# A change to a kernel

A Trainium2 kernel in raw Bass. Each change is traced through the code before it is run; then its result is given, and at the end why.

## The inputs

The reference program's inputs, by name, type and shape:

~~~text
x: float32 [64, 256, 256]
ctx_1024: float32 [64, 77, 256]
L0_attn_Wq: float32 [256, 256]
L0_attn_Wk: float32 [256, 256]
L0_attn_Wv: float32 [256, 256]
L0_xattn_wq: float32 [256, 256]
L0_xattn_bq: float32 [256]
L0_xattn_wk: float32 [256, 256]
L0_xattn_bk: float32 [256]
L0_xattn_wv: float32 [256, 256]
L0_xattn_bv: float32 [256]
L0_xattn_wo: float32 [256, 256]
L0_xattn_bo: float32 [256]
L0_ffn_w_gate: float32 [1024, 256]
L0_ffn_w_up: float32 [1024, 256]
L0_ffn_w_down: float32 [256, 1024]
L1_attn_qkv_w: float32 [768, 256]
L1_attn_qkv_b: float32 [768]
L1_attn_proj_w: float32 [256, 256]
L1_attn_proj_b: float32 [256]
L1_ffn_Wq: float32 [256, 256]
L1_ffn_bq: float32 [256]
L1_ffn_Wk: float32 [256, 256]
L1_ffn_bk: float32 [256]
L1_ffn_Wv: float32 [256, 256]
L1_ffn_bv: float32 [256]
L1_ffn_Wp: float32 [256, 256]
L1_ffn_bp: float32 [256]
L1_ffn_Wr: float32 [15, 256]
L1_ffn_br: float32 [15]
L1_ffn_Ws: float32 [2, 256]
L1_ffn_bs: float32 [2]
L1_ffn_temperature: float32 [16, 1, 1]
L1_ffn_query_embedding: float32 [16, 1, 16]
~~~

## The kernel

This version passes the check below. Parts that the changes do not touch are left out, as marked.

~~~python
from contextlib import ExitStack
import concourse.bass as bass
import numpy as np
from concourse import mybir
ALU = mybir.AluOpType
ACT = mybir.ActivationFunctionType
AX = mybir.AxisListType
F32 = mybir.dt.float32
BF16 = mybir.dt.bfloat16
P = 128
D = 256
S = 256
C = 77
H = 16
HD = D // H
FC = D // P
QT = S // P
# ... lines 18 to 31 left out
KEYS = {"A1": S, "A2": C, "A3": S, "A4": S}
# ... lines 33 to 78 left out
    p = [("core", att, s, p) for p in range(core_steps(att))]
# ... lines 80 to 82 left out
def after_core(att, s):
    steps = [("norm", att, s, 0), ("norm", att, s, 1)]
    if att == "A4":
        steps += [("oT", att, s), ("gate", att, s), ("oproj", att, s)]
    elif att != "A1":
        steps += [("oT", att, s), ("oproj", att, s)]
    return steps + [("ln", att, s)]
def mlp(s):
    f = ("F", s)
    return [("fq",) + f, ("xqT",) + f, ("gu",) + f + (0, 0), ("gu",) + f + (0, 1), ("hq",) + f + (0,),
            ("gu",) + f + (1, 0), ("gu",) + f + (1, 1), ("hT",) + f + (0,), ("hq",) + f + (1,),
            ("hT",) + f + (1,), ("down",) + f, ("ln",) + f]
def entry(phase, s):
    if phase == "A":
        return before_core("A1", s) + [("fetch", "A", s)] + core("A1", s) + after_core("A1", s) + [("store", "A1", s)]
    if phase == "B":
        q2, k2, v2, *rest2 = before_core("A2", s)
        return ([k2, v2, ("xT", "B", s), q2] + rest2 + core("A2", s) + after_core("A2", s) + mlp(s)
                + [("store", "F", s)])
    if phase == "C":
        return ([("xT", "C", s)] + before_core("A3", s) + [("fetch", "C", s)] + core("A3", s) + after_core("A3", s)
                + [("store", "A3", s), ("xT", "A3", s), ("dist", "A3", s), ("store", "D", s)])
    return ([("path", "E", s), ("expand", "E", s), ("ln", "E", s), ("xT", "E", s)] + before_core("A4", s) + core("A4", s)
            + after_core("A4", s) + [("store", "A4", s)])
def last_use(phase, s):
    return {"A": ("v", "A1", s), "B": ("norm", "A2", s, 0), "C": ("norm", "A3", s, 0),
            "D": ("expand", "E", s)}[phase]
ORDER = {
    "A": ("000031110002030102003011333211010111221201211312230221212210002023312202200133231233131322"
# ... lines 112 to 123 stand in the diff
    late = [load] + chain[cut:] if used < cut else chain[cut:used + 1] + [load] + chain[used + 1:]
    return late + chain[:cut]
def orders(phase):
    streams = range(STREAMS[phase])
    turns = [iter(turn_of(phase, s)) for s in streams]
    body = [next(turns[int(digit)]) for digit in ORDER[phase]]
    assert len(body) == sum(len(turn_of(phase, s)) for s in streams)
    ahead = {step for s in streams for step in entry(phase, s)[:AHEAD[phase][s]]}
    before = [("load", phase, s) for s in streams] + [step for step in body if step in ahead]
    after = [step for step in body if step not in ahead and step[0] != "load"]
# ... lines 134 to 143 stand in the diff
    return []
def signals(step):
    kind, att = step[0], step[1]
    if kind in ("load", "store", "fetch"):
        return []
    token_q = att in ("A3", "A4")
    queries, keys = ["q_rounded", "q_ready"], ["k_rounded", "k_ready"]
    return {
# ... lines 152 to 154 left out
        "rot": ["pool_step", "rotated", "dve_step", "k_rotated"] if att == "A3" else ["squared", "norms2"] + ["pool_step"] * 3
# ... lines 156 to 159 left out
        "shift": ["q_shifted"] * 2,
        "core": ["scores_ready", "probs_ready"] * 4,
        "pv": ["weighted"],
        "take": ["out_taken"],
# ... lines 164 to 170 stand in the diff
        "fq": ["dve_step"] * 8 + ["xq_ready"],
        "xqT": ["xqT_ready"],
        "gu": ["tanh_ready", "gated", "hid_ready"],
        "hq": ["dve_step"] * 6 + ["hq_ready"],
        "hT": ["hqT_ready"],
        "down": ["down_taken"],
        "dist": ["pool_step", "squares_ready", "dist_ready"],
        "path": ["dve_step", "path_ready"],
        "expand": ["x4_used"],
    }[kind]
def emptied_by(use):
    kind = use[0]
    if kind == "pv":
# ... lines 184 to 189 stand in the diff
    if kind == "gu":
        return "gated" if use[-1] == "gate" else "hid_ready"
    if kind == "q":
        return "q_tokens" if att in ("A3", "A4") else "q_ready"
    if kind == "k":
        return "q_tokens" if att == "A3" else "k_ready"
# ... lines 196 to 202 stand in the diff
        self.line = line
        self.at, self.total, self.bank, self.banks = {}, {x: 0 for x in SIGNALS}, {}, [0] * BANKS
        self.turn, self.freed, self.core_before, self.group, self.freed_by = [], {}, {}, {}, {}
        latest, seen_steps, in_bank, cores = {}, {}, [None] * BANKS, []
        uses = 0
        for n, step in enumerate(line):
# ... lines 209 to 212 left out
            for x in signals(step):
                self.total[x] += 1
                self.at[n, x, seen.get(x, 0)] = self.at[n, x, -1] = self.total[x]
                seen[x] = seen.get(x, 0) + 1
            for use in bank_uses(step):
                b = uses % BANKS
                uses += 1
                self.banks[b] += step[0] != "pv"
                self.bank[n, use] = (b, self.banks[b])
                self.freed[n, use] = in_bank[b]
                in_bank[b] = (n, use)
            if step[0] == "core":
                self.group[n] = len(cores) % GROUPS
                self.core_before[n] = cores[-1] if cores else None
                if len(cores) >= GROUPS:
                    _, att, s, p = line[cores[-GROUPS]]
                    self.freed_by[n] = ("pv", att, s, octet_of(att, p))
                cores.append(n)
def build(nc, nb, io, out):
    stack = ExitStack()
    with stack:
        def sem(name):
            return stack.enter_context(nc.semaphore(name))
        def sb(name, shape, dt=F32, where=stack):
            return where.enter_context(nc.sbuf_tensor(name, shape, dt))
# ... lines 238 to 243 left out
        x_loaded = [sem(f"x_loaded{s}") for s in range(STREAMS["A"])]
        ctx_loaded = [sem(f"ctx_loaded{s}") for s in range(STREAMS["C"])]
        tokens_stored = {p: [sem(f"tokens_stored_{p}{s}") for s in range(STREAMS[p])] for p in PASSES}
        dist_stored = [sem(f"dist_stored{s}") for s in range(STREAMS["C"])]
# ... lines 248 to 253 left out
        found_ready, turn_ready, answer_ready = sem("found_ready"), sem("turn_ready"), sem("answer_ready")
        pj = [stack.enter_context(nc.psum_tensor(f"pj{i}", [P, HALF], F32)) for i in range(BANKS)]
        st = [stack.enter_context(nc.psum_tensor(f"st{i}", [P, HALF], F32)) for i in range(4)]
        x_dram = {p: nc.dram_tensor(f"x_{p}_scratch", [nb, P, QT * D], F32, kind="Internal").ap() for p in "ABC"}
# ... lines 258 to 264 stand in the diff
        wg, wu = sb("wg", [P, FC, HID], BF16), sb("wu", [P, FC, HID], BF16)
        wd = sb("wd", [P, HC, D], BF16)
        wq_inv = sb("wq_inv", [P, 3])
        ones_b = sb("ones_b", [P, S], BF16)
        ident, ident_b = sb("ident", [P, P]), sb("ident_b", [P, P], BF16)
        mask = sb("mask", [P, 4])
        rope_cos, rope_sin = sb("rope_cos", [P, QT, HD]), sb("rope_sin", [P, QT, HD])
        neg_half = sb("neg_half", [P, S])
        ones = sb("ones", [P, S])
        power = sb("power", [P, QT * H])
        twice = sb("twice", [P, S])
        def mask_col(i, n=P):
            return mask[0:n, i:i + 1]
        with ExitStack() as setup:
            wf = [sb(f"wf{i}", [P, 2048], F32, setup) for i in range(3)]
            wt = sb("wt", [P, 2048], F32, setup)
            small = sb("setup_small", [P, 16], F32, setup)
# ... lines 282 to 289 stand in the diff
                      (ident[:], io["ident"]), (mask[:], io["mask"]),
                      (rope_cos[:].rearrange("p t d -> p (t d)"), io["rope_cos"]),
                      (rope_sin[:].rearrange("p t d -> p (t d)"), io["rope_sin"])]
            @block.sync
            def _(sp):
                for dst, src in loads:
                    sp.dma_start(dst, src).then_inc(consts_loaded, 16)
# ... lines 297 to 309 left out
            def _(act):
                act.wait_ge(consts_loaded, 16 * len(loads))
# ... lines 312 to 317 left out
            def _(dve):
# ... lines 319 to 325 left out
                link(dve.tensor_tensor_scan(twice[:], ones[:], wt[:, 0:S], -2.0, ALU.mult, ALU.add))
                dve.wait_ge(consts_loaded, 16 * len(loads))
                for i in range(3):
                    link(dve.tensor_reduce(small[:, i:i + 1], wf[i][:], AX.X, ALU.add,
# ... lines 330 to 334 left out
                for i, q in enumerate((wg, wu, wd)):
                    flat = q[:].rearrange("p a b -> p (a b)")
                    link(dve.tensor_scalar(wt[:], wf[i][:], small[:, 6 + i:7 + i], MAGIC, ALU.mult, ALU.add))
# ... lines 338 to 342 left out
                link(dve.tensor_tensor(temp_sp[:], spx[:, 3, :], spx[:, 2, :], ALU.add))
                link(dve.tensor_tensor(qe_sp[:], qe_sp[:], temp_sp[:].unsqueeze(2).to_broadcast([P, H, HD]),
                                       ALU.mult))
        class Tiles:
            def __init__(self, phase, where):
                def each(name, shape, dt=F32):
                    return [sb(f"{phase}{name}_{s}", shape, dt, where) for s in range(STREAMS[phase])]
                def views(of, pattern, **sizes):
                    return [t[:].rearrange(pattern, **sizes) for t in of]
# ... lines 352 to 358 stand in the diff
                keys, nt = KEYS[att], tiles_of(att)
                self.x0, self.x = each("x0", [P, QT, D]), each("x", [P, QT, D])
                self.ke = [each(f"k{e}", [P, FC, keys]) for e in range(2)]
                self.qe2 = each("q", [P, 2, FC, S])
                self.qe = [part(self.qe2, e) for e in range(2)]
                self.kb = each("kb", [P, FC, keys], BF16)
                self.qb = [each(f"qb{e}", [P, FC, S], BF16) for e in range(2)]
                self.vv = each("v", [P, nt, H, VW])
                self.mp = each("mp", [P, QT, FC, P])
                self.rc = each("rc", [P, QT, H])
                self.stats, self.mv = each("stats", [P, QT, 6]), each("mv", [P, QT, 2])
                self.ve, self.rstd = each("ve", [P, QT, 2]), each("rstd", [P, QT, 2])
                self.pr = [[sb(f"{phase}pr{i}_{g}", [P, QT, S], F32, where) for g in range(4)] for i in range(GROUPS)]
                if phase == "A":
                    self.x0T, self.outT, self.at = each("x0T", [P, FC, S]), each("outT", [P, H // 4, S]), each("at", [P, QT, D])
                    self.res = self.at
                else:
                    self.xT, self.res = each("xT", [P, FC, S]), each("res", [P, QT, D])
                if phase == "B":
                    self.outT, self.at, self.atT = each("outT", [P, H // 4, S]), each("at", [P, QT, D]), each("atT", [P, FC, S])
                    self.ctxT = each("ctxT", [P, FC, C])
                    self.xq, self.xqT = each("xq", [P, QT, D], BF16), each("xqT", [P, FC, S], BF16)
# ... lines 381 to 383 left out
                    self.xq_f = self.at
                    self.hqT = [t[:].rearrange("p g n -> p (g n)").bitcast(BF16).rearrange(
                        "p (t j n) -> p t j n", t=QT, j=HC) for t in self.outT]
                if phase in "CD":
                    self.qk, self.qr = each("qk", [P, 2, QT, D]), each("qr", [P, 2, QT, D])
                    self.outT = views(self.qk, "p i t d -> p (i t) d")
                    self.at, self.atT = part(self.qr, 0), part(self.qr, 1)
                if phase == "C":
                    self.ctxT, self.csq, self.dist = each("ctxT", [P, FC, C]), each("csq", [P, FC, C]), each("dist", [C, S])
                    self.xsq, self.r2, self.r3 = self.qe[0], self.res, self.ke[0]
                if phase == "D":
                    self.path, self.ctx = each("path", [C, S]), each("ctx", [C, D])
                    self.ends = each("ends", [C, 2])
                    self.sq = views(part(self.qk, 1), "p t (h d) -> p (t h) d", h=H)
                    self.nrm = each("nrm", [P, 2, QT, H])
                    self.lg, self.ex = each("lg", [P, QT, H + 1]), each("ex", [P, QT, H + 1])
                    self.top, self.gs = each("top", [P, QT, 8]), each("gs", [P, 16, QT])
        def segment(phase, tiles, line, base, where):
            counts = Counts(line)
            att, w, row, split = PASSES[phase][0], tiles.w, tiles.row, tiles.split
            x0, x, vv, kb, qb, mp, outT = tiles.x0, tiles.x, tiles.vv, tiles.kb, tiles.qb, tiles.mp, tiles.outT
            rc, at, res, stats, mv = tiles.rc, tiles.at, tiles.res, tiles.stats, tiles.mv
            ve, rstd, pr, ke, qe = tiles.ve, tiles.rstd, tiles.pr, tiles.ke, tiles.qe
            if phase == "A":
                x0T = tiles.x0T
            else:
                xT, atT = tiles.xT, tiles.atT
            if phase == "B":
                ctxT, xq, xqT, hq, qsc = tiles.ctxT, tiles.xq, tiles.xqT, tiles.hq, tiles.qsc
                th, hid, xq_f, hqT = tiles.th, tiles.hid, tiles.xq_f, tiles.hqT
            if phase in "CD":
                qk, qr = tiles.qk, tiles.qr
# ... lines 416 to 421 stand in the diff
            class Clock:
                def __init__(self, eng):
                    self.eng, self.n, self.step, self.turn, self.latest, self.seen = eng, None, None, None, {}, {}
# ... lines 425 to 427 left out
                def wait(self, name, step, nth=-1):
                    if step in self.latest:
                        self.eng.wait_ge(sems[name], base[name] + counts.at[self.latest[step], name, nth])
                def tell(self, ins, name, step):
                    n = self.seen.get(name, 0)
                    assert step == self.step and (self.n, name, n) in counts.at, (name, step, n)
                    self.seen[name] = n + 1
                    ins.then_inc(sems[name], 1)
                def link(self, ins, name):
                    n = self.seen.get(name, 0)
# ... lines 438 to 444 stand in the diff
                    self.eng.wait_ge(bank_full[b], base["bank"][b] + k)
                def wait_bank_free(self, use):
                    before = counts.freed[self.n, use]
                    if before is not None:
                        name, step, nth = emptied_by(before[1])
                        self.wait(name, step, nth)
                def filled(self, ins, use):
                    ins.then_inc(bank_full[counts.bank[self.n, use][0]], 1)
                def stored(self, semaphore):
                    if self.turn > 0:
                        self.eng.wait_ge(semaphore, 16 * self.turn)
            def walk(eng, do):
# ... lines 457 to 462 left out
            def rotate(eng, dst, src, tmp, link, tell):
                dst, src, tmp = (t.rearrange("p t (h d) -> p t h d", h=H) for t in (dst, src, tmp))
                cos = rope_cos[:].unsqueeze(2).to_broadcast([P, QT, H, HD])
                sin = rope_sin[:].unsqueeze(2).to_broadcast([P, QT, H, HD])
                eng.tensor_tensor(dst, src, cos, ALU.mult)
                eng.tensor_tensor(tmp[:, :, :, 0::2], src[:, :, :, 1::2], sin[:, :, :, 0::2], ALU.mult)
                link(eng.tensor_tensor(tmp[:, :, :, 1::2], src[:, :, :, 0::2], sin[:, :, :, 1::2], ALU.mult))
                tell(eng.tensor_tensor(dst, dst, tmp, ALU.add))
            @block.sync
            def _(sp):
# ... lines 473 to 475 left out
                def do(ck, step):
                    kind, what, s = step[:3]
                    b = ck.turn * STREAMS[phase] + s
                    if kind == "load":
                        tokens = x0[s][:].rearrange("p a b -> p (a b)")
                        if phase == "A":
                            ck.wait("v_ready", ("v", "A1", s))
                            moves = [(x0T[s][:].rearrange("p a b -> p (a b)"), io["xT"])]
                        elif phase == "B":
                            ck.wait("base_ready", ("norm", "A2", s, 0))
                            moves = [(ctxT[s][:].rearrange("p a b -> p (a b)"), io["ctxT"]), (tokens, x_dram["A"])]
                        elif phase == "C":
                            ck.wait("base_ready", ("norm", "A3", s, 0))
                            moves = [(tokens, x_dram["B"])]
                        else:
                            ck.wait("x4_used", ("expand", "E", s))
                            moves = [(ctx[s][:], io["ctx"]), (tokens, x_dram["C"])]
                            for i in range(2):
                                part = turns_dram[b:b + 1, i:i + C] if isinstance(b, int) else turns_dram[bass.ds(b, 1), i:i + C]
                                sp.dma_start(ends[s][:, i:i + 1].unsqueeze(1), part.rearrange("o (p n) -> p o n", n=1)).then_inc(
                                    inputs_loaded[phase][s], 16)
                        for dst, src in moves:
                            sp.dma_start(dst.unsqueeze(1), one(src, b)).then_inc(inputs_loaded[phase][s], 16)
                    elif kind == "fetch" and what == "A":
                        ck.wait("x_used", ("norm", "A1", s, 1))
                        sp.dma_start(x0[s][:].rearrange("p a b -> p (a b)").unsqueeze(1),
                                     one(io["x"], b)).then_inc(x_loaded[s], 16)
                    elif kind == "fetch":
                        ck.wait("dist_ready", ("dist", "A3", s))
                        sp.dma_start(ctxT[s][:].rearrange("p a b -> p (a b)").unsqueeze(1),
                                     one(io["ctxT"], b)).then_inc(ctx_loaded[s], 16)
                    elif what == "D":
                        ck.wait("dist_ready", ("dist", "A3", s))
                        sp.dma_start(one(dist_dram, b), dist[s][:].unsqueeze(1)).then_inc(dist_stored[s], 16)
                    else:
                        ck.wait("x_ready", ("ln", what, s))
                        sp.dma_start(one(x_dram[phase], b),
                                     x[s][:].rearrange("p a b -> p (a b)").unsqueeze(1)).then_inc(
# ... lines 514 to 520 left out
            def _(pe):
# ... lines 522 to 550 left out
                def scores(ck, step):
# ... lines 552 to 555 left out
                    ck.wait("q_shifted", ("shift", att, s, c), nth=e)
                    heads = core_heads(att, p)
                    for i, (k, n) in enumerate(key_tiles(att)):
                        for bank, half, h in heads:
                            c, p0, e = place(h)
                            if i == 0 and half == 0 and counts.core_before[ck.n] is not None:
                                ck.wait("probs_ready", line[counts.core_before[ck.n]], nth=bank)
                            at = max(i, half) * S
# ... lines 564 to 567 left out
                def weighted_values(ck, step):
# ... lines 569 to 574 left out
                    for quad in (2 * octet, 2 * octet + 1):
                        for i, (k, n) in enumerate(tiles_):
                            for h in range(4 * quad, 4 * quad + 4):
                                r, at = 32 * (h % 4), quad % 2 * S
# ... lines 579 to 583 left out
                def do(ck, step):
                    kind, att, s = step[:3]
                    if kind in ("q", "k", "v"):
                        if att == "A1":
                            src = x0T[s]
                            if kind == "q":
                                loaded(ck, step, 1)
                        elif att == "A2" and kind != "q":
                            src = ctxT[s]
                            if kind == "k":
                                loaded(ck, step, 2)
                        else:
                            src = xT[s]
# ... lines 597 to 600 left out
                        if kind == "v" or att == "A3" or (att == "A4" and kind == "q"):
                            tiles = key_tiles(att) if kind != "q" else [(0, P), (P, P)]
# ... lines 603 to 611 left out
                    elif kind == "max":
# ... lines 613 to 620 left out
                        for hh in range(len(heads[0])):
                            for t in range(QT):
                                for i in range(2):
# ... lines 624 to 628 left out
                                    if (hh, t) == (len(heads[i]) - 1, QT - 1):
                                        ck.filled(ins, step + (i,))
                    elif kind == "shift":
# ... lines 632 to 636 left out
                        ck.filled(ins, step)
                    elif kind == "core":
                        scores(ck, step)
                    elif kind == "pv":
                        weighted_values(ck, step)
                    elif kind == "norm":
# ... lines 643 to 646 left out
                        for g in range(H // 4):
                            ins = pe.transpose(ck.bank(step)[:, g * P:(g + 1) * P], outT[s][:, g, t * P:(t + 1) * P],
                                               ident[:])
                        ck.filled(ins, step)
# ... lines 651 to 659 stand in the diff
                            turn(ck, step, x0[s][:], ident[:])
                        elif att == "C":
                            loaded(ck, step, 1)
                            turn(ck, step, x0[s][:], ident[:])
# ... lines 664 to 669 left out
                    elif kind == "gu":
# ... lines 671 to 673 left out
                        for name, wt_ in (("gate", wg), ("up", wu)):
                            use = step + (name,)
                            ck.wait_bank_free(use)
                            for f in range(FC):
                                ins = pe.matmul(ck.bank(use)[:], xqT[s][:, f, t * P:(t + 1) * P],
                                                wt_[:, f, half * HALF:(half + 1) * HALF],
                                                start=(f == 0), stop=(f == FC - 1))
                            ck.filled(ins, use)
                    elif kind == "hT":
# ... lines 683 to 688 left out
                        ck.filled(ins, step)
                    elif kind == "down":
# ... lines 691 to 696 left out
                        ck.filled(ins, step)
                    elif kind == "dist":
# ... lines 699 to 702 left out
                        for i, (lhs, rhs) in enumerate(((ctxT[s][:, 0, :], xT[s][:, 0, :]), (ctxT[s][:, 1, :], xT[s][:, 1, :]),
                                                        (neg_half[:, 0:C], xsq[s][:, 0, :]), (csq[s][:, 0, :], neg_half[:]))):
                            ins = pe.matmul(ck.bank(step)[0:C, 0:S], lhs, rhs, start=(i == 0), stop=(i == 3))
                        ck.filled(ins, step)
                    elif kind == "expand":
                        ck.wait("path_ready", ("path", "E", s))
                        ck.wait_bank_free(step)
                        for t in range(QT):
                            ins = pe.matmul(ck.bank(step)[:, t * D:(t + 1) * D], path[s][:, t * P:(t + 1) * P],
                                            ctx[s][:], start=True, stop=True)
# ... lines 713 to 725 stand in the diff
                def put_queries(ck, step, att):
                    s = step[2]
                    ck.wait_bank_full(step)
                    bank = ck.bank(step)[:].rearrange("p (c n) -> p c n", c=FC)
                    for dst, signal in ((qb, "q_rounded"), (qe, "q_ready")):
                        for e in range(2):
                            ins = act.activation(dst[e][s][:], bank, ACT.Copy, scale=mask_col(e))
                        ck.tell(ins, signal, step)
                def put_keys(ck, step, att):
# ... lines 735 to 737 left out
                    bank = ck.bank(step)[:].rearrange("p (c n) -> p c n", c=FC)
                    ck.tell(act.activation(kb[s][:, :, 0:n], bank[:, :, 0:n], ACT.Copy), "k_rounded", step)
# ... lines 740 to 743 left out
                def do(ck, step):
# ... lines 745 to 749 left out
                    elif kind == "core":
# ... lines 751 to 753 left out
                        for bank, half, h in core_heads(att, step[3])[-4:]:
                            ck.wait("scores_ready", step, nth=bank)
# ... lines 756 to 758 left out
                    elif kind == "take":
                        octet = step[3]
                        ck.wait("weighted", ("pv", att, s, octet))
                        ins = act.activation(outT[s][:, 2 * octet:2 * octet + 2].rearrange("p a b -> p (a b)"),
                                             ck.bank(("pv", att, s, octet))[:],
                                             ACT.Copy)
                        ck.tell(ins, "out_taken", step)
                    elif kind in ("xT", "oT"):
                        dst, name = (xT[s], "xT_ready") if kind == "xT" else (atT[s], "attnT_ready")
                        ck.wait_bank_full(step)
                        ins = act.activation(dst[:].rearrange("p a b -> p (a b)"), ck.bank(step)[:], ACT.Copy)
                        ck.tell(ins, name, step)
                    elif kind == "xqT":
                        ck.wait_bank_full(step)
                        ins = act.activation(xqT[s][:].rearrange("p a b -> p (a b)"),
                                             ck.bank(step)[:].bitcast(BF16)[:, 0:FC * S], ACT.Copy)
                        ck.tell(ins, "xqT_ready", step)
                    elif kind == "gu":
                        t, half = step[3:]
                        use = step + ("gate",)
                        ck.wait_bank_full(use)
                        ins = act.activation(th[s][:, half, :], ck.bank(use)[:], ACT.Tanh, scale=qsc[s][:, t, 4:5])
                        ck.tell(ins, "tanh_ready", step)
                    elif kind == "hT":
                        t = step[3]
                        ck.wait_bank_full(step)
                        ins = act.activation(hqT[s][:, t].rearrange("p a b -> p (a b)"),
# ... lines 786 to 791 stand in the diff
                    else:
                        return
                walk(act, do)
            @block.gpsimd
            def _(pool):
                def link(ck, ins):
                    ck.link(ins, "pool_step")
                def do(ck, step):
# ... lines 800 to 804 left out
                    elif kind == "rot" and att == "A4":
                        ck.wait("q_tokens", ("q", att, s))
                        src = qk[s][:, 0].rearrange("p t (h d) -> p (t h) d", h=H)
                        dst = qr[s][:, 0].rearrange("p t (h d) -> p (t h) d", h=H)
                        ck.tell(pool.tensor_tensor(sq[s][:], src, src, ALU.mult), "squared", step)
# ... lines 810 to 812 left out
                        link(ck, pool.tensor_tensor(nrm[s][:, 0], nrm[s][:, 1],
                                                    temp_sp[:].unsqueeze(1).to_broadcast([P, QT, H]), ALU.mult))
                        link(ck, pool.tensor_tensor(
                            dst, src, nrm[s][:, 0].rearrange("p t h -> p (t h)").unsqueeze(2)
                            .to_broadcast([P, QT * H, HD]), ALU.mult))
                        qr4 = qr[s][:, 0].rearrange("p t (h d) -> p t (h d)", h=H)
                        emb = qe_sp[:].rearrange("p h d -> p (h d)").unsqueeze(1).to_broadcast([P, QT, D])
                        ck.tell(pool.tensor_tensor(qr4, qr4, emb, ALU.add), "rotated", step)
# ... lines 821 to 828 left out
                        ck.tell(pool.tensor_tensor(res[s][:], (x if att == "A4" else x0)[s][:], bias, ALU.add),
                                "base_ready", step)
# ... lines 831 to 853 left out
            def _(dve):
                def link(ck, ins):
                    ck.link(ins, "dve_step")
                def do(ck, step):
# ... lines 858 to 873 left out
                    elif kind == "v":
                        ck.wait_bank_full(step)
                        tiles = key_tiles(att)
                        n, nt = tiles[0][1], len(tiles)
                        src = ck.bank(step)[0:n, 0:nt * D].rearrange("p (t h d) -> p t h d", t=nt, h=H)
# ... lines 879 to 885 left out
                    elif kind == "max":
                        for i, heads in enumerate(max_heads(att, step[3])):
# ... lines 888 to 891 left out
                            src = ck.bank(step + (i,))[:].rearrange("p (h t n) -> p t h n", h=m, t=QT)[:, :, :, 0:KEYS[att]]
                            ins = dve.tensor_reduce(dst, src, AX.X, ALU.max, negate=True)
                            ck.tell(ins, "max_done", step)
                    elif kind == "shift":
                        ck.wait_bank_full(step)
                        ck.wait("q_ready", ("q" if att in ("A1", "A2") else "qT", att, s))
                        for e in range(2):
                            queries = qe[e][s][:, step[3], :]
                            ins = dve.scalar_tensor_tensor(out=queries, in0=ck.bank(step)[:, 0:S], scalar=mask_col(2 + e),
                                                           in1=queries, op0=ALU.mult, op1=ALU.add)
                            ck.tell(ins, "q_shifted", step)
                    elif kind == "norm":
# ... lines 904 to 907 left out
                        o = ck.bank(step)[:].rearrange("p (h w) -> p h w", h=H)
                        link(ck, dve.reciprocal(rc[s][:, t, :].unsqueeze(2), o[:, :, HD:HD + 1]))
                        ins = dve.tensor_tensor(at[s][:, t].rearrange("p (h d) -> p h d", h=H), o[:, :, 0:HD],
                                                rc[s][:, t, :].unsqueeze(2).to_broadcast([P, H, HD]), ALU.mult)
                        ck.tell(ins, "normed", step)
                        if att == "A1" and t == 1:
                            dve.wait_ge(x_loaded[s], 16 * (ck.turn + 1))
# ... lines 915 to 928 stand in the diff
                        dve.wait_ge(inputs_loaded[phase][s], 16 * 4 * (ck.turn + 1))
                        link(ck, dve.tensor_scalar(path[s][:], twice[0:C, :], ends[s][:, 1:2], None, ALU.is_le))
                        ck.tell(dve.scalar_tensor_tensor(out=path[s][:], in0=twice[0:C, :], scalar=ends[s][:, 0:1],
                                                         in1=path[s][:], op0=ALU.is_ge, op1=ALU.mult), "path_ready", step)
                    elif kind == "expand":
                        ck.wait_bank_full(step)
                        ck.wait("x_ready", ("ln", "A4", s))
                        ins = dve.tensor_tensor(res[s][:], ck.bank(step)[:].rearrange("p (t d) -> p t d", t=QT),
                                                x0[s][:], ALU.add)
                        ck.tell(ins, "x4_used", step)
                    elif kind == "down":
                        ck.wait_bank_full(step)
                        bank = ck.bank(step)[:].rearrange("p (t d) -> p t d", t=QT)
                        for t in range(QT):
                            ins = dve.scalar_tensor_tensor(out=res[s][:, t], in0=bank[:, t], scalar=qsc[s][:, t, 10:11],
                                                           in1=x[s][:, t], op0=ALU.mult, op1=ALU.add)
                        ck.tell(ins, "down_taken", step)
                        ck.wait("down_taken", step)
                    elif kind == "ln":
                        if att == "A1":
                            ck.wait("x_used", ("norm", att, s, 1))
                        if att == "E":
                            ck.wait("x4_used", ("expand", att, s))
                        if att in ("A2", "A3", "A4"):
                            ck.wait("proj_taken", ("oproj", att, s))
                        for t in range(QT):
                            ins = dve.bn_stats(stats[s][:, t, :], res[s][:, t, :])
# ... lines 956 to 976 left out
                    elif kind == "gu":
# ... lines 978 to 982 left out
                        ins = dve.scalar_tensor_tensor(out=hid[s][:, half], in0=th[s][:, half], scalar=1.0,
                                                       in1=ck.bank(g)[:], op0=ALU.add, op1=ALU.mult)
# ... lines 985 to 989 left out
                    elif kind == "hq":
                        t = step[3]
                        q = qsc[s][:, t]
                        ck.wait("hid_ready", ("gu", att, s, t, 1))
# ... lines 994 to 1000 left out
                        link(ck, dve.tensor_scalar(flat, flat, q[:, 11:12], MAGIC, ALU.mult, ALU.add))
# ... lines 1002 to 1005 left out
                    elif kind == "dist":
                        ck.wait_bank_full(step)
                        ck.stored(dist_stored[s])
# ... lines 1009 to 1019 stand in the diff
                        link(ck, dve.tensor_reduce(gs[s][:, 1, :].unsqueeze(2), lg[s][:, :, nr:H + 1], AX.X, ALU.max))
                        dve.tensor_tensor(lg[s][:, :, 0:nr], lg[s][:, :, 0:nr],
                                          gs[s][:, 0, :].unsqueeze(2).to_broadcast([P, QT, nr]), ALU.subtract)
                        ck.tell(dve.tensor_tensor(lg[s][:, :, nr:H + 1], lg[s][:, :, nr:H + 1],
                                                    gs[s][:, 1, :].unsqueeze(2).to_broadcast([P, QT, 2]), ALU.subtract),
                                  "logits_ready", step)
                        ck.wait("exps_ready", step)
# ... lines 1027 to 1029 left out
                        dve.tensor_reduce(gs[s][:, 2, :].unsqueeze(2), ex[s][:, :, 0:nr], AX.X, ALU.add)
                        link(ck, dve.tensor_reduce(gs[s][:, 3, :].unsqueeze(2), ex[s][:, :, nr:H + 1], AX.X, ALU.add))
                        dve.tensor_reduce(gs[s][:, 4, :].unsqueeze(2), top[s][:, :, 0:ROUTED], AX.X, ALU.add)
                        dve.reciprocal(gs[s][:, 5, :], gs[s][:, 2, :])
                        link(ck, dve.reciprocal(gs[s][:, 6, :], gs[s][:, 3, :]))
                        e0, e1 = (ex[s][:, :, nr + i:nr + i + 1].rearrange("p t o -> p (t o)") for i in range(2))
                        dve.tensor_tensor(gs[s][:, 7, :], e0, gs[s][:, 6, :], ALU.mult)
                        dve.tensor_tensor(gs[s][:, 8, :], e1, gs[s][:, 6, :], ALU.mult)
                        link(ck, dve.tensor_tensor(gs[s][:, 9, :], gs[s][:, 4, :], gs[s][:, 5, :], ALU.mult))
                        dve.tensor_tensor(gs[s][:, 10, :], gs[s][:, 7, :], gs[s][:, 8, :], ALU.add)
                        link(ck, dve.tensor_tensor(gs[s][:, 11, :], gs[s][:, 8, :], gs[s][:, 9, :], ALU.mult))
                        dve.tensor_scalar(gs[s][:, 12, :], gs[s][:, 11, :], 2.0 * ROUTED, None, ALU.mult)
                        link(ck, dve.tensor_tensor(gs[s][:, 13, :], gs[s][:, 7, :], gs[s][:, 10, :], ALU.mult))
                        link(ck, dve.tensor_scalar(gs[s][:, 14, :], gs[s][:, 13, :], 2.0, None, ALU.mult))
                        link(ck, dve.tensor_tensor(gs[s][:, 15, :], gs[s][:, 14, :], gs[s][:, 12, :], ALU.add))
# ... lines 1045 to 1052 left out
        def run(phase):
            before, body, after, ahead = orders(phase)
            line = before + body * (nb // STREAMS[phase] - 1) + after
            with ExitStack() as where:
                tiles = Tiles(phase, where)
                with nc.Block() as fixed:
                    @fixed.sync
                    def _(sp):
# ... lines 1061 to 1066 stand in the diff
                        sp.wait_ge(weights_loaded, weights[0])
                    @fixed.vector
                    def _(dve):
                        for s in range(STREAMS[phase]):
                            dve.memset(tiles.mp[s][:], 0.0)
                            dve.memset(tiles.vv[s][:, :, :, HD:HD + 1], 1.0)
                            dve.memset(tiles.vv[s][:, :, :, HD + 1:VW], 0.0)
                        if tiles.split:
                            dve.wait_ge(weights_loaded, weights[0])
                        for n, out3 in tiles.split.items():
                            high, low, rest = (tiles.split_part[i][:] for i in range(3))
                            link_split(dve, dve.tensor_copy(high, tiles.row[n][:]))
                            link_split(dve, dve.tensor_tensor(rest, tiles.row[n][:], high, ALU.subtract))
                            link_split(dve, dve.tensor_scalar(out3[:], high, ident[:, 0:1], None, ALU.mult))
                            for i in (1, 2):
                                link_split(dve, dve.tensor_copy(low, rest))
                                link_split(dve, dve.tensor_tensor(rest, rest, low, ALU.subtract))
                                link_split(dve, dve.scalar_tensor_tensor(out=out3[:], in0=low, scalar=ident[:, i:i + 1],
                                                                         in1=out3[:], op0=ALU.mult, op1=ALU.add))
                counts = Counts(line)
                with ExitStack() as blocks:
                    segment(phase, tiles, line, base, blocks)
# ... lines 1089 to 1091 left out
        run("A")
        run("B")
        run("C")
        with ExitStack() as where:
# ... lines 1096 to 1121 left out
            def _(act):
# ... lines 1123 to 1129 left out
                for t in range(SLOTS):
                    if t > 0:
                        act.wait_ge(row_ready, t)
                    act.activation(cost[nb:P, t + 1, 0:1], cost[0:nb, t, W:W + 1], ACT.Copy).then_inc(seam_ready, 1)
                    if t + PART < SLOTS:
                        root(t + PART)
                for t in reversed(range(1, SLOTS)):
                    act.wait_ge(turn_ready, SLOTS - t)
                    act.activation(found[0:nb, W:W + 1], turn[nb:P, t:t + 1], ACT.Copy).then_inc(answer_ready, 1)
# ... lines 1139 to 1146 left out
            def _(dve):
# ... lines 1148 to 1156 left out
                for t in range(SLOTS):
# ... lines 1158 to 1162 left out
                    dve.tensor_tensor_scan(here[:, 1:W + 1], low, here[:, 1:W + 1], here[:, 0:1],
                                           ALU.min, ALU.add).then_inc(row_ready, 1)
# ... lines 1165 to 1205 left out
    g.update(w_gate=chunked(a["L0_ffn_w_gate"].T), w_up=chunked(a["L0_ffn_w_up"].T),
             w_down=chunked(a["L0_ffn_w_down"].T))
    g.update(A2_bq=a["L0_xattn_bq"], A2_bk=a["L0_xattn_bk"], A4_bk=a["L1_ffn_bk"], A2_bv=a["L0_xattn_bv"], A2_bo=a["L0_xattn_bo"], A3_bq=qkv_b[0:D], A3_bk=qkv_b[D:2 * D],
             A3_bv=qkv_b[2 * D:3 * D], A3_bo=a["L1_attn_proj_b"], A4_bq=a["L1_ffn_bq"], A4_bv=a["L1_ffn_bv"],
             A4_bo=a["L1_ffn_bp"])
# ... lines 1211 to 1224 left out
def program(nc, arrays, square, nb):
    io = {n: nc.dram_tensor(f"in_{n}", v.shape, mybir.dt.from_np(v.dtype), kind="ExternalInput").ap()
# ... lines 1227 to 1240 left out
~~~

## The check

Each version is built for the chip and then run in the instruction-level simulator with its race detector on. The run must end, and the outputs must be finite and agree with the reference within bounds. A version can fail by a data race, a semaphore race, a deadlock, NaN or inf, wrong values, a read of memory that it has not written, or a refusal by the build. The simulator fills memory that was never written with NaN and refuses most reads of bytes that still belong to an earlier tile.

## Change 1, to the kernel above

~~~diff
--- before.py
+++ after.py
@@ -112,12 +112,12 @@
           "303133122203303333"),
     "B": ("303232331303231030120310322321303033312131331212320130213111122013221223021132020133002211"
           "03230210203310200012131202230101001022032012010101"),
-    "C": ("230030000310101100102132100111311001031213121123302212122202011320222310333223332102032012"
-          "130233231312023013313322302331002220103232013203101310"),
-    "D": ("221203033331301300230103201333220332132301122131023220000213212232121101013312121211310210"
-          "13210122310212003000130233102210100013001323323203"),
+    "C": ("331000033303002311021020103223303010330233030013000202213012312101013001231220011133311103"
+          "131202121211230231122211021222031233221201323302321223"),
+    "D": ("313103031222312013032332201220211213102323222301330313121210122113201111223221303210011301"
+          "02020011000031102303001303210302232300133331002302"),
 }
-AHEAD = {"A": (8, 4, 1, 0), "B": (21, 21, 30, 32), "C": (13, 6, 7, 1), "D": (28, 33, 6, 14)}
+AHEAD = {"A": (8, 4, 1, 0), "B": (21, 21, 30, 32), "C": (33, 33, 28, 13), "D": (32, 33, 10, 21)}
 def turn_of(phase, s):
     chain, cut, load = entry(phase, s), AHEAD[phase][s], ("load", phase, s)
     used = chain.index(last_use(phase, s))
@@ -134,10 +134,12 @@
     return before, body, after, ahead
 def bank_uses(step):
     kind = step[0]
+    if step[:2] == ("oproj", "A4"):
+        return []
     if kind in ("q", "k", "v", "qT", "kT", "shift", "xT", "oT", "oproj", "xqT", "hT", "down",
-                "norm", "dist", "expand", "gate", "pv"):
+                "norm", "dist", "expand", "pv"):
         return [step]
-    if kind == "max":
+    if kind == "max" or kind == "gate":
         return [step + (0,), step + (1,)]
     if kind == "gu":
         return [step + ("gate",), step + ("up",)]
@@ -164,7 +166,7 @@
         "norm": ["dve_step", "normed"] + ["x_used"] * (att == "A1" and step[-1] == 1)
         + ["base_ready"] * (att != "A1" and step[-1] == 0),
         "oT": ["attnT_ready"],
-        "gate": ["logits_taken", "dve_step", "logits_ready", "exps_ready"] + ["dve_step"] * 7,
+        "gate": ["proj_copied"] * 2 + ["logits_taken"] * 2 + ["dve_step", "logits_ready", "exps_ready"] + ["dve_step"] * 7,
         "oproj": ["proj_taken"],
         "ln": ["dve_step", "var_ready", "pool_step", "pool_step", "x_ready"],
         "xT": ["xT_ready"],
@@ -184,6 +186,8 @@
         return "out_taken", ("take",) + use[1:], -1
     if kind == "max":
         return "max_done", use[:-1], use[-1]
+    if kind == "gate":
+        return "proj_copied", use[:-1], use[-1]
     return emptied_name(use), use[:-1] if kind == "gu" else use, -1
 def emptied_name(use):
     kind, att = use[0], use[1]
@@ -196,7 +200,7 @@
     return {"v": "v_ready", "qT": "q_ready", "kT": "k_ready", "shift": "q_shifted", "xT": "xT_ready",
             "norm": "normed", "oT": "attnT_ready", "oproj": "proj_taken", "xqT": "xqT_ready",
             "hT": "hqT_ready", "down": "down_taken", "dist": "dist_ready", "expand": "x4_used",
-            "gate": "logits_taken"}[kind]
+            }[kind]
 SIGNALS = sorted({x for p in PASSES for step in entry(p, 0) for x in signals(step)})
 class Counts:
     def __init__(self, line):
@@ -258,7 +262,6 @@
         x_dram["D"] = out
         dist_dram = nc.dram_tensor("dist_scratch", [nb, C, S], F32, kind="Internal").ap()
         turns_dram = nc.dram_tensor("turns_scratch", [nb, SLOTS], F32, kind="Internal").ap()
-        gate_w = sb("gate_w", [P, FC, H + 1])
         gate_b = sb("gate_b", [P, H + 1])
         temp_sp = sb("temp_sp", [P, H])
         qe_sp = sb("qe_sp", [P, H, HD])
@@ -282,8 +285,7 @@
             spx = sb("spx", [P, 4, H], F32, setup)
             block = setup.enter_context(nc.Block())
             loads = [(wf[0][:], io["w_gate"]), (wf[1][:], io["w_up"]), (wf[2][:], io["w_down"])]
-            loads += [(gate_w[:].rearrange("p a b -> p (a b)"), io["gate_w"]),
-                      (gate_b[:], io["gate_b"][None, :].partition_broadcast(P).rearrange("p o d -> p (o d)")),
+            loads += [(gate_b[:], io["gate_b"][None, :].partition_broadcast(P).rearrange("p o d -> p (o d)")),
                       (temp_sp[:], io["temperature"][None, :].partition_broadcast(P).rearrange("p o d -> p (o d)")),
                       (qe_sp[:].rearrange("p h d -> p (h d)"),
                        io["query_embedding"][None, :].partition_broadcast(P).rearrange("p o d -> p (o d)")),
@@ -352,7 +354,8 @@
                 def part(of, i):
                     return [t[:, i] for t in of]
                 att = PASSES[phase][0]
-                self.w = {n: sb(n, [P, FC, D], F32, where) for n in io["square_weights"] if n.startswith(att)}
+                self.w = {n: sb(n, [P, FC, D], F32, where) for n in io["square_weights"] if n.startswith(att) and n != "A4_wo"}
+                self.proj_gate = sb("proj_gate", [P, FC, D + H + 1], F32, where) if phase == "D" else None
                 self.row = {n: sb(n, [P, D], F32, where) for n in ALL_BIASES if n.startswith(att)}
                 self.split = {n: sb(n + "_split", [P, D], BF16, where) for n in SPLIT_BIASES if n.startswith(att)}
                 self.split_part = [sb(f"{phase}split{i}", [P, D], BF16 if i < 2 else F32, where) for i in range(3)] if self.split else []
@@ -416,6 +419,7 @@
             if phase == "C":
                 ctxT, csq, xsq, dist, r2, r3 = tiles.ctxT, tiles.csq, tiles.xsq, tiles.dist, tiles.r2, tiles.r3
             if phase == "D":
+                proj_gate = tiles.proj_gate
                 path, ctx, ends, sq, nrm = tiles.path, tiles.ctx, tiles.ends, tiles.sq, tiles.nrm
                 lg, ex, top, gs = tiles.lg, tiles.ex, tiles.top, tiles.gs
             block = where.enter_context(nc.Block())
@@ -438,7 +442,7 @@
                     self.tell(ins, name, self.step)
                     self.wait(name, self.step, nth=n)
                 def bank(self, use):
-                    step = use[:-1] if use[0] in ("gu", "max") else use
+                    step = use[:-1] if use[0] in ("gu", "max", "gate") else use
                     return pj[counts.bank[self.latest[step], use][0]]
                 def wait_bank_full(self, use):
                     b, k = counts.bank[self.n, use]
@@ -651,9 +655,8 @@
                     elif kind == "oT":
                         ck.wait("normed", ("norm", att, s, 1))
                         turn(ck, step, at[s][:], ident[:])
-                    elif kind == "oproj":
-                        if att != "A4":
-                            ck.wait("attnT_ready", ("oT", att, s))
+                    elif kind == "oproj" and att != "A4":
+                        ck.wait("attnT_ready", ("oT", att, s))
                         tokens(ck, step, w[f"{att}_wo"], atT[s], [(0, P), (P, P)])
                     elif kind == "xT":
                         if att == "B":
@@ -713,13 +716,12 @@
                         ck.filled(ins, step)
                     elif kind == "gate":
                         ck.wait("attnT_ready", ("oT", att, s))
-                        ck.wait_bank_free(step)
                         for t in range(QT):
+                            ck.wait_bank_free(step + (t,))
                             for f in range(FC):
-                                ins = pe.matmul(ck.bank(step)[:, t * (H + 1):(t + 1) * (H + 1)],
-                                                atT[s][:, f, t * P:(t + 1) * P], gate_w[:, f, :],
-                                                start=(f == 0), stop=(f == FC - 1))
-                        ck.filled(ins, step)
+                                ins = pe.matmul(ck.bank(step + (t,))[:, 0:D + H + 1], atT[s][:, f, t * P:(t + 1) * P],
+                                                proj_gate[:, f, :], start=(f == 0), stop=(f == FC - 1))
+                            ck.filled(ins, step + (t,))
                 walk(pe, do)
             @block.scalar
             def _(act):
@@ -786,6 +788,10 @@
                                              ck.bank(step)[:].bitcast(BF16), ACT.Copy)
                         ck.tell(ins, "hqT_ready", step)
                     elif kind == "gate":
+                        for t in range(QT):
+                            ck.wait_bank_full(step + (t,))
+                            ck.wait("logits_taken", step, nth=t)
+                            ck.tell(act.activation(at[s][:, t], ck.bank(step + (t,))[:, 0:D], ACT.Copy), "proj_copied", step)
                         ck.wait("logits_ready", step)
                         ins = act.activation(ex[s][:], lg[s][:], ACT.Exp)
                         ck.tell(ins, "exps_ready", step)
@@ -915,14 +921,15 @@
                             ck.wait("normed", step)
                             ck.tell(dve.tensor_tensor(res[s][:], x0[s][:], at[s][:], ALU.add), "x_used", step)
                     elif kind == "oproj":
-                        ck.wait_bank_full(step)
-                        bank = ck.bank(step)[:].rearrange("p (t d) -> p t d", t=QT)
                         ck.wait("base_ready", ("norm", att, s, 0))
                         if att == "A4":
+                            ck.wait("proj_copied", ("gate", att, s))
                             for t in range(QT):
-                                ins = dve.scalar_tensor_tensor(out=res[s][:, t], in0=bank[:, t], scalar=gs[s][:, 15, t:t + 1],
+                                ins = dve.scalar_tensor_tensor(out=res[s][:, t], in0=at[s][:, t], scalar=gs[s][:, 15, t:t + 1],
                                                                in1=res[s][:, t], op0=ALU.mult, op1=ALU.add)
                         else:
+                            ck.wait_bank_full(step)
+                            bank = ck.bank(step)[:].rearrange("p (t d) -> p t d", t=QT)
                             ins = dve.tensor_tensor(res[s][:], bank, res[s][:], ALU.add)
                         ck.tell(ins, "proj_taken", step)
                     elif kind == "path":
@@ -1009,11 +1016,10 @@
                         ins = dve.tensor_scalar(dist[s][:], ck.bank(step)[0:C, 0:S], -2.0, 0.0, ALU.mult, ALU.max)
                         ck.tell(ins, "dist_ready", step)
                     elif kind == "gate":
-                        ck.wait_bank_full(step)
-                        src = ck.bank(step)[:, 0:QT * (H + 1)].rearrange("p (t n) -> p t n", t=QT)
-                        ins = (dve.tensor_tensor(lg[s][:], src, gate_b[:].unsqueeze(1).to_broadcast([P, QT, H + 1]),
-                                                 ALU.add))
-                        ck.tell(ins, "logits_taken", step)
+                        for t in range(QT):
+                            ck.wait_bank_full(step + (t,))
+                            ck.tell(dve.tensor_tensor(lg[s][:, t, :], ck.bank(step + (t,))[:, D:D + H + 1], gate_b[:], ALU.add),
+                                    "logits_taken", step)
                         ck.wait("logits_taken", step)
                         nr = H - 1
                         dve.tensor_reduce(gs[s][:, 0, :].unsqueeze(2), lg[s][:, :, 0:nr], AX.X, ALU.max)
@@ -1061,6 +1067,9 @@
                         loads = [(t[:].rearrange("p a b -> p (a b)"), io[n]) for n, t in tiles.w.items()]
                         loads += [(t[:], io[n][None, :].partition_broadcast(P).rearrange("p o d -> p (o d)"))
                                   for n, t in tiles.row.items()]
+                        if phase == "D":
+                            loads += [(tiles.proj_gate[:, :, 0:D], io["A4_wo"].rearrange("p (a b) -> p a b", a=FC)),
+                                      (tiles.proj_gate[:, :, D:D + H + 1], io["gate_w"].rearrange("p (a b) -> p a b", a=FC))]
                         for dst, src in loads:
                             sp.dma_start(dst, src).then_inc(weights_loaded, 16)
                         weights[0] += 16 * len(loads)
~~~

### Trace

1. The hunks, in order.
 - ORDER and AHEAD: new digit strings and cuts for passes C and D.
 - `bank_uses`: A4 `oproj` takes no bank and `gate` takes two.
 - `signals`: `gate` gains `proj_copied` twice, and `logits_taken` becomes two.
 - `emptied_by`/`emptied_name`: a gate bank is emptied by `proj_copied`, nth = t.
 - `gate_w` and its load go.
 - Tiles: A4_wo leaves `w`, and `proj_gate` [128, 2, 273] F32 enters in pass D.
 - `bank()`: strips the last index of a gate use.
 - PE: `oproj` skips A4, and `gate` runs 273-column matmuls, one bank per t.
 - ACT `gate`: copies columns 0:256 of each bank into `at[s][:, t]`.
 - DVE `oproj`: reads `at` for A4.
 - DVE `gate`: adds the bias per t.
 - Pass setup: two new DMAs into `proj_gate`.

2. Do the digit strings fit the chains? `next(turns[...])` stops the build if one digit is too frequent. New C: 90 + 54 = 144 digits; counting by tens gives 36 each of 0, 1, 2, 3. New D: 90 + 50 = 140; the count gives 35 each. The old strings are also 144 and 140 long, and `entry` is unchanged, so the chains hold 35 and 34 steps plus a load. The assert holds.

3. Do the new cuts put a load too early? In C the tail is norm 0, norm 1, oT, oproj, ln, store A3, xT A3, dist, store D, at indices 26 to 34. Cuts 33, 33 and 28 exceed 26, so the turn is `[load] + chain[cut:] + chain[:cut]`. The load writes `x0` after `ck.wait("base_ready", ("norm", "A3", s, 0))`, and base is the last reader of `x0`. With cut 33 the load precedes dist of the previous turn, but dist reads `ctxT` and `xT`. The next `fetch` into `ctxT` waits `dist_ready`. Cut 13 uses the other branch, which places the load after index 26. In D the last use is `expand`, index 1, below every cut (32, 33, 10, 21); the load waits `x4_used`, told by DVE after expand has read `x0` and PE has read `ctx`. The load order is closed.

4. Do stores and loads meet at wrong counts? Each stream has its own `inputs_loaded`. The second load of a stream goes out only after the consumer of the first has signalled, so no wait for 64 can be met by increments of the next turn. In D the count is 16 * 4 per turn: two `ends` moves, `ctx`, tokens. It agrees.

5. Bank accounting for `gate`. `bank_uses` gives (step,0) and (step,1). Each raises `banks[b]` by 1, and PE calls `ck.filled(ins, step + (t,))` once for each t. `wait_bank_full(step + (t,))` looks up the same key. `bank()` strips t for `latest`. A4 `oproj` has no use left, and neither PE nor DVE asks for a bank there: DVE's `wait_bank_full(step)` moved into the else. Total uses per turn stay at two (previously gate 1, oproj 1).

6. The matmul itself. 273 fp32 columns are 1092 bytes, inside one 2 KiB bank. `start` on f = 0 and `stop` on f = 1 form one group per bank, so the bank-wide clearing of written bits that the Trainium skill (PSUM) describes reaches no second open group. The moving operand `proj_gate[:, f, :]` is contiguous, and `atT` is fenced by `attnT_ready`.

7. Can ACT and DVE read one bank together? That skill page says two engines on one bank and quadrant collide, reads against reads included. For t = 0, DVE waits for the bank and adds columns 256:273 into `lg`, telling `logits_taken` #1. ACT does `ck.wait("logits_taken", step, nth=t)` before its copy of columns 0:256. For t = 1, the same with #2. DVE on bank 1 while ACT is on bank 0 is legal. The next owner waits `proj_copied` nth t, which follows both reads. No collision.

8. Signal totals. ACT tells `proj_copied` twice and DVE `logits_taken` twice, as listed. One `link` after `logits_taken`, then `logits_ready`, then links on gs 3, 6, 9, 11, 13, 14 and 15: seven. `exps_ready` comes from ACT. Each count matches its entry, and SIGNALS collects `proj_copied` from the same function. Each of these semaphores has one writing engine, in line order.

9. Does the gate step lock up? PE fills both banks after earlier steps free them. DVE t = 0 and 1 need only PE. ACT needs PE and DVE, then `logits_ready`. DVE needs `exps_ready` after its own adds. No ring forms. `oproj` on DVE waits `proj_copied`, from an earlier step.

10. Is `at` free when ACT writes it? In D `at` is `qr[:, 0]`. Its readers were the oT transposes; `attnT_ready` follows them, PE's gate matmuls wait on that, and ACT waits on those matmuls. After `oproj` reads it, who writes next? Pool's `rot` waits `q_tokens`; that q needs xT E, ln E and expand, and expand waits `x_ready` of ln A4, which waits `proj_taken`. The chain closes the reuse. `atT` is the other half, and `outT` lies in `qk`.

11. DVE `oproj` operands: `at`, `gs` and `res`, all SBUF, start partition 0. `gs` 15 was linked with a wait; `res` is fenced by `base_ready`, `at` by `proj_copied` total. The arithmetic is still projection times gate plus base.

12. Who fills `proj_gate`? Two DMAs cover columns 0:256 and 256:273 for both f, from 2-row views of arrays previously loaded flat. `weights_loaded` is counted by `len(loads)` after they are appended, and SP waits for it inside the fixed block. No printed line still names `gate_w` as a tile or `w["A4_wo"]`. Space: 2184 bytes replace 2048 + 136, so growth is zero.

13. Could the reordered lines refill a bank too early? A `pv` bank is freed only by a later `take`, so if BANKS uses fall between them, PE's wait for the bank does not reach that `take` (`wait` goes by `self.latest`), and PE may refill the bank before ACT has copied it. The order inside `core` and the constant BANKS are left out, so the spacing in the new strings cannot be followed by hand. Other uses are emptied within their own step, so they cannot be refilled too early in this way. The printed lines show no failure here.

14. Weighing: every new buffer use, wait and count closes. The riskiest new access is ACT's copy out of a bank that DVE also reads, closed by `ck.wait("logits_taken", step, nth=t)`. The residual risk is the new order around `pv` and `take`. The forecast is a pass.

Verdict before the run: it passes the check (chance of passing: 80 in 100).

### Result

The version passed the check. It also gave the right result on a Trainium2 chip.

## Why change 1 passed

A near version failed with a data race:

~~~text
PsumBankConflict: PSUM bank conflict (core 0): Activation READ(pj3) and the earlier DVE READ(pj3) both use PSUM bank 3, partitions 0-31, and nothing orders them: the earlier instruction is DVE instruction #8676 and engine Activation is only synchronized with DVE instructions through #8669.
Prior Instruction I-91606 : DVE TensorTensor wait:S[bank_full3]>=1343 out=[dt.float32@Dlg_1_set:[[34, 128], [1, 17]]] in=[dt.float32@pj3_set+256:[[512, 128], [1, 17]], dt.float32@gate_b_set:[[17, 128], [1, 17]]] op=AluOpType.add  update:S[logits_taken]++1
[cut]
~~~

From that version to this one:

~~~diff
--- before.py
+++ after.py
@@ -113,10 +113,10 @@
     "B": ("303232331303231030120310322321303033312131331212320130213111122013221223021132020133002211"
           "03230210203310200012131202230101001022032012010101"),
-    "C": ("230030000310101100102132100111311001031213121123302212122202011320222310333223332102032012"
-          "130233231312023013313322302331002220103232013203101310"),
-    "D": ("221203033331301300230103201333220332132301122131023220000213212232121101013312121211310210"
-          "13210122310212003000130233102210100013001323323203"),
+    "C": ("331000033303002311021020103223303010330233030013000202213012312101013001231220011133311103"
+          "131202121211230231122211021222031233221201323302321223"),
+    "D": ("313103031222312013032332201220211213102323222301330313121210122113201111223221303210011301"
+          "02020011000031102303001303210302232300133331002302"),
 }
-AHEAD = {"A": (8, 4, 1, 0), "B": (21, 21, 30, 32), "C": (13, 6, 7, 1), "D": (28, 33, 6, 14)}
+AHEAD = {"A": (8, 4, 1, 0), "B": (21, 21, 30, 32), "C": (33, 33, 28, 13), "D": (32, 33, 10, 21)}
 def turn_of(phase, s):
     chain, cut, load = entry(phase, s), AHEAD[phase][s], ("load", phase, s)
@@ -453,6 +453,4 @@
                         name, step, nth = emptied_by(before[1])
                         self.wait(name, step, nth)
-                        if step[0] == "gate":
-                            self.wait("logits_taken", step, nth)
                 def filled(self, ins, use):
                     ins.then_inc(bank_full[counts.bank[self.n, use][0]], 1)
@@ -793,4 +791,5 @@
                         for t in range(QT):
                             ck.wait_bank_full(step + (t,))
+                            ck.wait("logits_taken", step, nth=t)
                             ck.tell(act.activation(at[s][:, t], ck.bank(step + (t,))[:, 0:D], ACT.Copy), "proj_copied", step)
                         ck.wait("logits_ready", step)
~~~

The easiest place to break is the new pair of readers on one gate bank. For each t, DVE reads the last 17 columns, `ck.bank(step + (t,))[:, D:D + H + 1]`, to add `gate_b`. ACT copies columns 0:D of the same bank into `at[s][:, t]`. Both engines are released by the same PE fill, so `ck.wait_bank_full(step + (t,))` alone does not order one after the other.

The deciding rule is in the Trainium skill (PSUM): two engines on one bank and quadrant at once collide, reads against reads and disjoint columns included. The message applies the same rule.

`ck.wait("logits_taken", step, nth=t)` makes ACT start its copy for t only after DVE's add for t has signalled. ACT then tells `proj_copied`, so the next owner's wait on that count follows both reads.

The near version lacked that ACT wait. It made the bank's next owner wait for `logits_taken` in `wait_bank_free`, which protects the refill but not the two readers. Its message names the DVE add of `gate_b` from `pj3_set+256` into `Dlg_1_set`, instruction #8676, while Activation was synchronized only through #8669. It names the other side only as `Activation READ(pj3)`; that is likely the copy into `at`.

The trace in hindsight. The forecast was right. Step 7 decided it: it put the shared-bank read first in doubt and closed it with the ACT wait, the line that the near version lacks.

The digits recount to 36 of each in C and 35 in D, and the space to 2184 = 2048 + 136 bytes.

Step 13 rested on left-out lines: BANKS and the order inside `core` are not printed, so the `pv` and `take` spacing stayed open. The simulator's pass settles that this order runs to its end there. The chip run gave the right result too. Step 10's `q_tokens` chain also leans on a wait for `xT_ready` that is not printed; the race detector found nothing there.

To carry over. When a change makes two engines read different columns of one PSUM bank after a single fill, check for a wait between the two readers themselves; a wait by the bank's next owner does not order them.
